# A change to a kernel

A Trainium2 kernel in raw Bass. Each change is traced through the code before it is run; then its result is given, and at the end why.

## The inputs

From the reference program:

~~~python
kernel_name = 'mk_conv_attn_hybrid_d2_conv_nhwc128_r2_5cfb89'
~~~

The reference program's inputs, by name, type and shape:

~~~text
x: float32 [2, 32, 32, 64]
L0_conv_norm1_g: float32 [64]
L0_conv_norm1_b: float32 [64]
L0_conv_qkv_w: float32 [64, 192]
L0_conv_qkv_b: float32 [192]
L0_conv_rpb: float32 [4, 13, 13]
L0_conv_proj_w: float32 [64, 64]
L0_conv_proj_b: float32 [64]
L0_conv_norm2_g: float32 [64]
L0_conv_norm2_b: float32 [64]
L0_conv_fc1_w: float32 [64, 256]
L0_conv_fc1_b: float32 [256]
L0_conv_fc2_w: float32 [256, 64]
L0_conv_fc2_b: float32 [64]
L1_attn_Wq: float32 [64, 512]
L1_attn_Wk: float32 [64, 512]
L1_attn_Wv: float32 [64, 512]
L1_attn_Wu: float32 [512, 64]
L1_attn_bu: float32 [64]
L1_ffn_ffn_w1: float32 [33, 19, 64, 256]
L1_ffn_ffn_b1: float32 [33, 19, 256]
L1_ffn_ffn_w2: float32 [33, 19, 256, 64]
L1_ffn_ffn_b2: float32 [33, 19, 64]
L1_ffn_wq: float32 [33, 19, 64, 64]
L1_ffn_wk: float32 [33, 19, 64, 64]
L1_ffn_wv: float32 [33, 19, 64, 64]
L1_ffn_wo: float32 [33, 19, 64, 64]
L1_ffn_attn_mask: bool [33, 19]
L1_ffn_ffn_mask: bool [33, 19]
~~~

## The kernel

This version passes the check below. Parts that the changes do not touch are left out, as marked.

~~~python
from contextlib import ExitStack
import numpy as np
import concourse.bass as bass
from concourse import mybir
F32 = mybir.dt.float32
F16 = mybir.dt.float16
I32 = mybir.dt.int32
U8 = mybir.dt.uint8
ALU = mybir.AluOpType
ACT = mybir.ActivationFunctionType
AX = mybir.AxisListType
P = 128
B, HH, WW, C = 2, 32, 32, 64
TOK = HH * WW
NT = TOK // P
BLK = 512
NB = TOK // BLK
EPS = 1e-5
# ... lines 19 to 26 left out
NH1 = 8
NPAIR = NH1 // 2
GRP = 8
QT = BLK // P
# ... lines 31 to 35 left out
NCTL = 12
# ... lines 37 to 42 left out
def key_chunks(t):
    first, rows, kind = window_keys(t)
# ... lines 45 to 55 left out
def build(nc, a, out):
    ctx = ExitStack()
    with ctx:
        def sb(name, shape, dt=F32):
            return ctx.enter_context(nc.sbuf_tensor(name, shape, dt))
        def sem(name):
            return ctx.enter_context(nc.semaphore(name))
        PS = ctx.enter_context(nc.psum_tensor("PS", [P, 8, 512], F32))
        LO, HI, OB, YB = PS[:, 4, :], PS[:, 5, :], PS[:, 6, :], PS[:, 7, :]
        ident = sb("ident", [P, P])
# ... lines 66 to 75 left out
        pb0 = sb("pb0", [P, C])
        fc1 = sb("fc1", [C, HID])
        fb1 = sb("fb1", [P, 2])
# ... lines 79 to 88 stand in the diff
        xsq = sb("xsq", [P, NT, C])
        mean = sb("mean", [P, NT])
        var = sb("var", [P, NT])
        rstd = sb("rstd", [P, NT])
# ... lines 93 to 97 left out
        aS = sb("aS", [P, B * TOK], F16)
# ... lines 99 to 105 left out
        V = sb("V", [P, B * NT, P])
# ... lines 107 to 109 left out
        kS = sb("kS", [P, 2, B * TOK], F16)
# ... lines 111 to 138 left out
        def part_of_PT(*shape):
            n, names = int(np.prod(shape)), "abcdef"[:len(shape)]
            used[0] += n
            return PTrow[:, used[0] - n:used[0]].rearrange(
                f"p ({' '.join(names)}) -> p {' '.join(names)}", **dict(zip(names, shape)))
        tall = part_of_PT(NH0 * REL, WW)[0:WW]
        tabs = [part_of_PT(NH0, n, WW) for n in (WIN, WIN + ROWS - 1, WIN)]
# ... lines 146 to 152 stand in the diff
        x_loaded = [sem(f"x_loaded_{img}") for img in range(B)]
        zeroed = sem("zeroed")
# ... lines 155 to 177 left out
        side_filled = sem("side_filled")
        side_drained = {"act": sem("side_drained_by_scalar"), "dve": sem("side_drained_by_vector")}
# ... lines 180 to 182 left out
        normed = sem("normed")
        biased = sem("nat_residual_biased")
        c1 = core("glob")
        weights_loaded = sem("glob_weights_loaded")
        weights_split = sem("glob_weights_split")
        piece_filled = sem("glob_piece_filled")
        piece_high = sem("glob_piece_high_made")
        piece_drained = sem("glob_piece_drained")
# ... lines 191 to 193 left out
        routed_filled = sem("routed_piece_filled")
        routed_high = sem("routed_high_made")
        routed_split = sem("routed_split")
# ... lines 197 to 210 left out
        N2 = dict(y=B * NB)
# ... lines 212 to 221 left out
        SIDE = []
        def plan(img, what, banks, who):
            for n, bank in enumerate(banks):
                SIDE.append(((what, img, n), bank, who[n]))
        for img in range(B):
            plan(img, "x", ((0, 1), (2, 3))[img], ("act", "dve"))
# ... lines 228 to 233 stand in the diff
            plan(img, "h", (b0, b1, b0, b1), ("act",) * 4)
            plan(img, "mlp", (b1,), ("dve",))
            plan(img, "a", (b0, b1), ("dve", "dve"))
        order = {key: n for n, (key, _, _) in enumerate(SIDE)}
        split = [key for key, _, _ in SIDE if key[0] in "qka"]
        def side_bank(key):
            return PS[:, SIDE[order[key]][1], :]
        def side_wait(e, key):
            n = order[key]
# ... lines 243 to 248 stand in the diff
        SUM_STEP = 38
        LN2_STEP, LN3_STEP = SUM_STEP + LN + 1, at_step["mlp", 0][1] + LN + 1
# ... lines 251 to 289 left out
        def bias_table(emit, copy, kind, *args):
# ... lines 291 to 293 left out
            for di in range(ROWS):
# ... lines 295 to 297 left out
                part = slice(WW * di, WW * (di + 1))
                emit(di, copy(tabs[kind][part, :, start - first:start - first + WIN, :], toff[:, :, r:r + WIN, :], *args))
# ... lines 300 to 320 stand in the diff
        def pieces_at(i, pair, last):
            return [m for m, t in enumerate(steps_of(pair, last)) if t == i]
        def pieces_before(i, pair, last):
            return sum(t < i for t in steps_of(pair, last))
# ... lines 325 to 379 left out
        def _(pe):
            def fill(key, mms):
                n = order[key]
                before = [m for m in range(n) if SIDE[m][1] == SIDE[n][1]]
                if before:
                    side_wait(pe, SIDE[before[-1]][0])
                mms(side_bank(key)).then_inc(side_filled, 1)
            def turn_norm(what, img, k, twice=False):
                pe.wait_ge(normed, k)
                for blk in range(NB):
# ... lines 390 to 397 stand in the diff
            def queries_keys(what, img):
                w = wqk0[:, "qk".index(what)].rearrange("c h l d -> c (h l d)")
                for blk in range(NB):
                    if what == "q":
                        side_wait(pe, ("x", img, blk))
# ... lines 403 to 405 left out
            def value_tiles(img):
                for n, tiles in enumerate((range(NT), range(NT, NT + 2))):
                    def go(bank):
                        for m, j in enumerate(tiles):
                            t0, k = VTILES[j]
                            mm = pe.matmul(bank[0:k, m * C:(m + 1) * C], xT[:, img, t0:t0 + k], wqkv[:, 2, :],
                                           start=True, stop=True)
                        return mm
                    fill(("v", img, n), go)
            def hidden(img, blk):
                side_wait(pe, ("y", img, blk))
# ... lines 417 to 420 left out
            def mlp(img, tiles):
                def go(bank):
                    for t in tiles:
                        for half in range(2):
                            mm = pe.matmul(bank[:, t * C:(t + 1) * C], G0[:, half, t * P:(t + 1) * P],
                                           fc2[:, half, :], start=(half == 0), stop=(half == 1))
                    return mm
                if tiles[0] == 0:
                    side_wait(pe, ("h", img, 3))
                if tiles[-1] == NT - 1:
# ... lines 431 to 436 stand in the diff
                bank, slot = 4 + j // 9, j % 9
                mm = pe.matmul(PS[0:WW, bank, slot * NH0 * REL:(slot + 1) * NH0 * REL],
# ... lines 439 to 448 left out
            side_wait(pe, ("k", 0, 0))
            side_wait(pe, ("v", 0, 1))
            pe.wait_ge(bias_masked, 1)
            pe.wait_ge(w_loaded, W_LOADS)
            def nat_score(u):
                T, h = u // NH0, u % NH0
                img, t = T // NT, T % NT
                first, rows, kind = window_keys(t)
# ... lines 457 to 500 left out
            for i in range(UN0 + LAG_PROJ - NH0 + 1):
# ... lines 502 to 509 left out
                if i == at_step["x", 1][0]:
                    turn_norm("x", 1, 2)
                if i == at_step["q", 1][0]:
                    queries_keys("q", 1)
                if i == at_step["k", 1][0]:
# ... lines 515 to 520 stand in the diff
                    hidden(0, 0)
                if i == at_step["H", 0][0]:
                    hidden(0, 1)
                if 0 <= i - at_step["mlp", 0][0] < NT // 2:
# ... lines 525 to 554 stand in the diff
                if i < MLP_STEPS:
                    k = NT // MLP_STEPS
                    mlp(1, range(k * i, k * i + k))
                if i == INPUT_STEP:
                    turn_norm("a", 1, 6, twice=True)
            def glob_pair(pair, steps=range(UP), cur=True, prev=True, last=False, beside=None):
                bu, bg, bp = (product(pair, k, pe) for k in (UP, GP, NPC))
                nxt = pair + 1 if isinstance(pair, int) else pe.snap(pair + 1)
# ... lines 563 to 565 left out
                for i in steps:
                    if cur:
                        if i in (0, UP // B):
                            pe.wait_ge(piece_drained, bp + (HALF if i == 0 else NPC))
                            pe.sem_inc(gate, 1)
                        if i >= 2 or prev:
                            pe.wait_ge(c1["exped"], bu + (i - 1))
                        lane, q0, k0 = i % 2, i // 2 * P, i // (UP // B) * TOK
# ... lines 574 to 580 stand in the diff
                    if live(u):
                        pe.wait_ge(c1["exped"], bu + (u + 1))
                        for half, bank, turned, drained in ((0, LO, "lo_turned", "lo_drained"),
# ... lines 584 to 592 left out
                    k = i - SUM - GRP * g
                    if live(g) and k < NT - 1:
                        if k == 0:
                            pe.wait_ge(c1["lo_drained"], bu + GRP * (g + 1))
# ... lines 597 to 604 stand in the diff
                                mm = pe.matmul(OB[cols, :], V[:, g % GP // 2 * NT + kt, cols],
                                               PT[:, g % 2, lane, kt, :], start=(kt == 0), stop=(kt == NT - 1))
                        if kt == NT - 1:
                            mm.then_inc(c1["out_summed"], 1)
                    for m in pieces_at(i, pair, last) if cur else ():
# ... lines 610 to 622 stand in the diff
                        if cur:
                            pe.wait_ge(piece_drained, bp + (HALF + pieces_before(i, pair, last)))
                        pe.sem_inc(gate, 1)
# ... lines 626 to 645 left out
            def show_row(bank=YB):
                pe.transpose(bank[0:1, 0:C], aT[:, 0:1], ident[0:C, 0:C]).then_inc(row_turned, 1)
            for i in range(PROJ + GRP * (GP - 1) - UP + 1):
                if i == STATE_STEPS[0]:
                    pe.wait_ge(c1["exped"], NPAIR * UP)
                    pe.wait_ge(normed, 3 * B + 1)
                    turn_state(0)
                    turn_state(1)
                if i == STATE_STEPS[1]:
                    pe.wait_ge(r3["lo_drained"], 1)
                    show_row(PS[:, 2, :])
                glob_pair(NPAIR, steps=(i,), cur=False)
            pe.wait_ge(normed, 3 * B + 2)
            turn_state(2)
# ... lines 660 to 671 stand in the diff
                            for lane in range(2):
                                t0 = lane * TOK + (blk * QT + j) * P
                                for part in range(2):
# ... lines 675 to 681 left out
                    m.then_inc(routed_filled, 1)
                pe.wait_ge(routed_split, bp + N_SPLIT)
# ... lines 684 to 697 left out
            def feed(nf, step, slot):
                base = lambda k: pe.snap(nf * k)
# ... lines 700 to 702 left out
                def piece(mms):
# ... lines 704 to 710 left out
                for blk in range(B * NB):
                    pe.wait_ge(ffn_split, bs + (3 + blk))
                    pe.sem_inc(gate, 1)
                    for half in range(2):
                        def go(bank):
                            for part in range(2):
                                m = pe.matmul(bank, w1S[:, part, half * P:(half + 1) * P],
                                              hS[:, blk * BLK:(blk + 1) * BLK], start=(part == 0), stop=(part == 1))
                            return m
# ... lines 720 to 742 left out
        def act_attention(act, s, base, ngroups):
            n = GRP * ngroups
            bu, bg = base(n), base(ngroups)
            for i in range(n + LAG_YD):
                if i < n:
# ... lines 748 to 750 left out
                    act.activation(prob[:, i % 3, :], scores2[i % 2], ACT.Exp, bias=negm[:, i % 4:i % 4 + 1],
                                   scale=1.0, accum_out=rsum[:, i % 4:i % 4 + 1]).then_inc(s["exped"], 1)
# ... lines 753 to 763 left out
        def _(act):
# ... lines 765 to 775 left out
            for n, sc in enumerate((HD0 ** -0.5, 1.0)):
                ins = act.activation(wqk0[:, n], wqkv[:, n].rearrange("c (h o d) -> c h o d", h=NH0, o=1)
                                     .to_broadcast([C + 1, NH0, 2, HD0]), ACT.Copy, scale=sc)
            ins.then_inc(heads_doubled, 1)
            def drain(key, out, func, **kw):
                act.wait_ge(side_filled, order[key] + 1)
                n = out.shape[0]
                ins = act.activation(out, side_bank(key)[0:n, :], func, **kw)
                ins.then_inc(*((side_high, 1) if key in split else (side_drained["act"], 1)))
            def drain_x(img, what, col):
                drain((what, img, 0), xT[0:C, img, 0:BLK], ACT.Identity, scale=norm[:, col:col + 1],
                      bias=norm[:, col + 1:col + 2])
            def drain_q(img):
                for blk in range(NB):
                    drain(("q", img, blk), q0S[:, img, 0, blk * BLK:(blk + 1) * BLK], ACT.Copy)
            def drain_k(img):
                for blk in range(NB):
                    drain(("k", img, blk), k0S[:, img, blk * BLK:(blk + 1) * BLK], ACT.Copy)
            def drain_h(img, blk):
                for half in range(2):
                    drain(("h", img, 2 * blk + half), G0[:, half, blk * BLK:(blk + 1) * BLK], ACT.Gelu,
                          bias=fb1[:, half:half + 1], scale=1.0)
            def drain_a(img):
# ... lines 799 to 804 stand in the diff
            drain_q(0)
            drain_k(0)
            bias_table(lambda di, ins: ins.then_inc(last_table_made, 1), act.activation, 2, ACT.Copy)
            for i in range(UN0 + LAG_DRAIN - NH0 + 1):
# ... lines 809 to 818 left out
                if 0 <= u < UN0 and u % 2 == 0:
                    act.wait_ge(c0["lo_turned"], u // 2 + 1)
                    nat_drain(act.activation, ACT.Copy, LO, u).then_inc(c0["lo_drained"], 1)
                if i >= LAG_DRAIN and (i - LAG_DRAIN) % NH0 == 0:
                    T = (i - LAG_DRAIN) // NH0
                    act.wait_ge(c0["out_summed"], T + 1)
                    act.activation(OT0[:, T % 2, :], OB[:, 0:P], ACT.Copy).then_inc(c0["out_drained"], 1)
                if i == at_step["x", 1][1]:
                    drain_x(1, "x", 0)
                if i == at_step["q", 1][1]:
# ... lines 829 to 834 stand in the diff
                    drain_h(0, 0)
                if i == at_step["H", 0][1]:
# ... lines 837 to 844 stand in the diff
                                         bank[:, 0:half * P].rearrange("p (t c) -> p t c", t=half), ACT.Copy)
                else:
                    dst = kS[:, lane] if what == "k" else qS[:, 0, lane]
                    ins = act.activation(dst[:, blk * BLK:(blk + 1) * BLK], bank, ACT.Copy,
# ... lines 849 to 858 stand in the diff
                if i == INPUT_STEP:
                    drain_a(1)
            def glob_pair(pair, steps=range(UP), cur=True, prev=True, last=False, beside=None):
                bu, bg, bp = (product(pair, k, act) for k in (UP, GP, NPC))
                def live(index):
                    return cur if index >= 0 else prev
                for i in steps:
                    if cur:
# ... lines 867 to 869 left out
                        act.activation(prob[:, i % 4, :], scores2[i % 2], ACT.Exp, bias=negm[:, i % 4:i % 4 + 1],
                                       scale=1.0, accum_out=sums[:, i // GRP, (i % GRP) // 2, i % 2:i % 2 + 1])\
# ... lines 872 to 878 stand in the diff
                    if live(u):
                        g, lane, qt = u // GRP, u % 2, (u % GRP) // 2
                        act.wait_ge(c1["lo_turned"], bu + (u + 1))
                        act.activation(PT[:, g % 2, lane, 0:4, qt * P:(qt + 1) * P],
                                       LO.rearrange("p (k q) -> p k q", k=4), ACT.Copy).then_inc(c1["lo_drained"], 1)
                    g = (i - OUT_DRAIN) // GRP
                    if (i - OUT_DRAIN) % GRP == 0 and live(g):
                        act.wait_ge(c1["out_summed"], bg + (g + 1))
                        act.activation(OT[:, g % 2, :], OB, ACT.Copy).then_inc(c1["out_drained"], 1)
# ... lines 888 to 894 left out
            for i in range(OUT_DRAIN + GRP * (GP - 1) - UP + 1):
                glob_pair(NPAIR, steps=(i,), cur=False)
                if i == STATE_STEPS[0]:
                    drain_state(0, PS[:, 0, :])
            drain_state(1, LO)
            def high_state(made, pieces):
# ... lines 901 to 903 left out
                for n in range(pieces):
                    toks = slice(n * size, (n + 1) * size)
                    act.activation(hS[0:C, toks], aT[:, toks], ACT.Copy).then_inc(made, 1)
            def attend(na, step, slot):
                base = lambda k: act.snap(na * k)
                high_state(routed_high, 2)
                act.wait_ge(attn_loaded, base(48) + 48)
# ... lines 911 to 919 stand in the diff
                blo = act.snap(nf * (B * NB))
                act.wait_ge(ffn_loaded, act.snap(nf * 80) + 80)
                for rows in (slice(0, C), slice(C, P)):
                    act.activation(w1S[rows, 0], w1s[:, :], ACT.Copy).then_inc(ffn_high, 1)
# ... lines 924 to 930 left out
                for two, bank in enumerate((LO, HI)):
                    act.wait_ge(ffn_out_filled, act.snap(nf * 2) + (two + 1))
                    act.activation(aT[:, 2 * two * BLK:(2 * two + 1) * BLK], bank[0:C, :], ACT.Identity,
                                   bias=b2s[0:C, 0:1], scale=1.0).then_inc(rf["lo_drained"], 1)
            scan(act, attend, feed, None)
        @block.gpsimd
        def _(pool):
            chain = [0]
            def link(ins):
                chain[0] += 1
                ins.then_inc(pool_chain, 1)
                pool.wait_ge(pool_chain, chain[0])
# ... lines 943 to 945 left out
            for base in (-(WW - 1 + WIN - 1), 1 - (WIN - 1)):
                link(pool.affine_select(out=shift[:, :, :], in_=shift[:, :, :], compare_op=ALU.not_equal, fill=1.0,
                                        base=base, pattern=[[0, 2], [1, WW]], channel_multiplier=1))
# ... lines 949 to 965 left out
            def power(k):
                pool.wait_ge(ln_chain, k * LN)
                pool.tensor_tensor(rstd[:, :], var[:, :], minus_half[:, :], ALU.pow).then_inc(rstd_made, 1)
# ... lines 969 to 973 left out
            pool.sem_inc(zeroed, 1)
            link(pool.iota(count_i[:, :], [[1, NSTEP]], base=0, channel_multiplier=0))
            link(pool.tensor_copy(steps4[:, :], count_i[:, :]))
            link(pool.tensor_copy(opfrac[:, :], count_i[:, 0:NOPS]))
# ... lines 978 to 992 stand in the diff
        def dve_attention(dve, s, base, ngroups, y_out):
            n = GRP * ngroups
            bu, bg = base(n), base(ngroups)
# ... lines 996 to 1019 left out
        def _(dve):
            def bc(v, k=NT):
                return v.rearrange("p (t o) -> p t o", o=1).to_broadcast([P, k, C])
            def rows(v, k=NT):
                return v.rearrange("p (o c) -> p o c", o=1).to_broadcast([P, k, C])
            def moment(k, x, n):
                buf = xn[:, (k - 1) % 2]
                if n:
                    dve.wait_ge(ln_chain, (k - 1) * LN + n)
                if n == 0:
                    ins = dve.tensor_reduce(mean[:, :], x, AX.X, ALU.add)
                elif n == 1:
                    ins = dve.tensor_scalar(mean[:, :], mean[:, :], 1.0 / C, None, ALU.mult)
                elif n == 2:
                    ins = dve.tensor_tensor(buf, x, bc(mean[:, :]), ALU.subtract)
                elif n == 3:
                    ins = dve.tensor_tensor(xsq[:, :, :], buf, buf, ALU.mult)
                elif n == 4:
                    ins = dve.tensor_reduce(var[:, :], xsq[:, :, :], AX.X, ALU.add)
                else:
                    ins = dve.tensor_scalar(var[:, :], var[:, :], 1.0 / C, EPS, ALU.mult, ALU.add)
                ins.then_inc(ln_chain, 1)
            def moments(k, x):
                for n in range(LN):
                    moment(k, x, n)
            def divide(k, twice=False):
# ... lines 1046 to 1053 stand in the diff
                dve.wait_ge(side_filled, order[key] + 1)
                return side_bank(key)
            def tiles_of(img):
                return slice(img * NT, (img + 1) * NT)
            def drain_x(img, what, col):
                bank = filled((what, img, 1))
                dve.tensor_scalar(xT[0:C, img, BLK:TOK], bank[0:C, :], norm[:, col:col + 1], norm[:, col + 1:col + 2],
                                  ALU.mult, ALU.add).then_inc(side_drained["dve"], 1)
            def split_bank(key):
                dve.wait_ge(side_high, split.index(key) + 1)
# ... lines 1064 to 1074 left out
            def drain_v(img):
                for m, tiles in enumerate((range(NT), range(NT, NT + 2))):
                    bank = filled(("v", img, m))
                    t0, full, k = tiles[0], len(tiles) - 1, VTILES[tiles[-1]][1]
                    for p, lo, n in ((P, 0, full), (k, full, 1)):
                        ins = dve.tensor_copy(
# ... lines 1081 to 1133 left out
            for i in range(UN0 + 3):
# ... lines 1135 to 1183 left out
                if i == at_step["y", 0][1]:
                    drain_x(0, "y", 2)
                if i == at_step["mlp", 0][1]:
                    add_mlp(0)
                if 0 < i - at_step["mlp", 0][1] <= LN:
                    moment(4, xall[:, tiles_of(0), :], i - at_step["mlp", 0][1] - 1)
                if i == LN3_STEP:
                    divide(4, twice=True)
                if i == at_step["a", 0][1]:
# ... lines 1193 to 1200 stand in the diff
                    ins = dve.tensor_copy(V[:, blk * QT + half:(blk + 1) * QT, :],
                                          bank[:, half * P:].rearrange("p (t c) -> p t c", t=half))
                elif what == "k":
                    low = kS[C:P, lane, toks]
                    ins = dve.scalar_tensor_tensor(low, bank[C:P, :], scales[0], low, ALU.mult, ALU.subtract)
                else:
                    ins = dve.scalar_tensor_tensor(qS[:, 1, lane, toks], bank, scales[1], qS[:, 0, lane, toks],
                                                   ALU.mult, ALU.subtract)
                ins.then_inc(done, 1)
# ... lines 1210 to 1219 stand in the diff
                if 0 <= i - ADD_STEP < LN // 2:
                    for n in range(2):
                        moment(6, xall[:, tiles_of(1), :], 2 * (i - ADD_STEP) + n)
# ... lines 1223 to 1227 left out
            def glob_pair(pair, steps=range(UP), cur=True, prev=True, last=False, beside=None):
                bu, bg, bp, bw = (product(pair, k, dve) for k in (UP, GP, NPC, 3 * GP))
                def live(index):
                    return cur if index >= 0 else prev
                for i in steps:
                    if cur:
                        dve.wait_ge(c1["scored"], bu + (i + 1))
                        dve.tensor_reduce(negm[:, i % 4:i % 4 + 1], scores2[i % 2], AX.X, ALU.max, negate=True)\
                           .then_inc(c1["maxed"], 1)
# ... lines 1237 to 1243 stand in the diff
                        dve.wait_ge(c1["hi_turned"], bu + (u + 1))
                        dve.tensor_copy(PT[:, g % 2, lane, 4:8, qt * P:(qt + 1) * P],
                                        HI.rearrange("p (k q) -> p k q", k=4)).then_inc(c1["hi_drained"], 1)
                    g = (i - Y_DRAIN) // GRP
                    if (i - Y_DRAIN) % GRP == 0 and live(g):
# ... lines 1249 to 1252 left out
                        dve.tensor_tensor(yw[:, :, :, :], YB.rearrange("p (t l c) -> p t l c", t=QT, l=2),
                                          weight[:, slot].rearrange("p t (l o) -> p t l o", o=1)
                                          .to_broadcast([P, QT, 2, C]), ALU.mult).then_inc(c1["y_drained"], 1)
                        part = x2[:, slot * QT:(slot + 1) * QT, :]
                        dve.wait_ge(c1["y_drained"], bg + (g + 1))
                        dve.tensor_tensor(part, part, yw[:, :, 0, :], ALU.add).then_inc(weighed, 1)
                        dve.wait_ge(weighed, bw + (3 * g + 2))
                        dve.tensor_tensor(part, part, yw[:, :, 1, :], ALU.add).then_inc(weighed, 1)
# ... lines 1261 to 1267 stand in the diff
            with dve.Fori(1, NPAIR - 1) as pair:
                glob_pair(pair)
            glob_pair(NPAIR - 1, last=True)
            cn = [0]
            def link(ins):
                cn[0] += 1
                ins.then_inc(codes_made, 1)
                dve.wait_ge(codes_made, cn[0])
# ... lines 1276 to 1281 left out
            def choose(now, bank=YB):
                base = now * NCTL
                n = [0]
                def link(ins):
                    n[0] += 1
                    ins.then_inc(ctl_chain, 1)
                    dve.wait_ge(ctl_chain, base + n[0])
# ... lines 1289 to 1325 left out
            def low_state(high, done, base, pieces):
                size = B * TOK // pieces
                for n in range(pieces):
                    toks = slice(n * size, (n + 1) * size)
                    dve.wait_ge(high, base + (n + 1))
                    dve.tensor_tensor(hS[C:P, toks], aT[:, toks], hS[0:C, toks], ALU.subtract).then_inc(done, 1)
            def attend(na, step, slot):
                base = lambda k: dve.snap(na * k)
                by, bp = base(N2["y"]), base(N_SPLIT)
                low_state(routed_high, routed_split, bp, 2)
                twice = ws[:, :, :].rearrange("c n (o d) -> c n o d", o=1).to_broadcast([C, 3, 2, C])
# ... lines 1337 to 1345 stand in the diff
                        dve.tensor_copy(aT[:, lane * TOK + g * BLK:lane * TOK + (g + 1) * BLK], YB[0:C, :])\
                           .then_inc(c2["y_drained"], 1)
                dve_attention(dve, c2, base, 2, y_out)
            def feed(nf, step, slot):
                bhi = dve.snap(nf * (B * NB))
                bs = dve.snap(nf * N_FSPLIT)
                for n, rows in enumerate((slice(0, C), slice(C, P))):
                    dve.wait_ge(ffn_high, bs + (1 + n))
                    dve.tensor_tensor(w1S[rows, 1], w1s[:, :], w1S[0:C, 0], ALU.subtract).then_inc(ffn_split, 1)
# ... lines 1355 to 1366 left out
            for blk in range(B * NB):
                which, bank = (("lo", LO), ("hi", HI))[blk % 2]
                dve.wait_ge(re[which + "_filled"], blk // 2 + 1)
                part = x2[:, blk * QT:(blk + 1) * QT, :]
# ... lines 1371 to 1373 left out
        def _(sp):
            x_tok = a["x"].rearrange("b i j c -> (b i j) c").rearrange("(g p) c -> p g c", p=P)
            for img in range(B):
                tiles = slice(img * NT, (img + 1) * NT)
# ... lines 1378 to 1384 left out
            sp.wait_ge(zeroed, 1)
            def load(dst, src, **kw):
                sp.dma_start(dst, src, **kw).then_inc(w_loaded, 16)
# ... lines 1388 to 1393 left out
            sp.dma_start(mask8[:, 0, :, :], a["L1_ffn_attn_mask"].rearrange("(o s) n -> o s n", o=1)).then_inc(late_loaded, 16)
            sp.dma_start(mask8[:, 1, :, :], a["L1_ffn_ffn_mask"].rearrange("(o s) n -> o s n", o=1)).then_inc(late_loaded, 16)
            for n, name in enumerate(("L1_attn_Wq", "L1_attn_Wk", "L1_attn_Wv")):
# ... lines 1397 to 1405 stand in the diff
                n = sp.value_load(control[0:1, bass.ds(slot, 1), 1:2], min_val=0, max_val=NOPS - 1)
                return lambda name: a["L1_ffn_" + name][bass.ds(step, 1), bass.ds(n, 1)]
            def attend(na, step, slot):
                w = of(step, slot)
                for dst, name in ((ws[:, 0, :], "wk"), (ws[:, 1, :], "wq"), (ws[:, 2, :], "wv")):
                    sp.dma_start(dst, w(name).rearrange("s n c d -> (s n c) d")).then_inc(attn_loaded, 16)
# ... lines 1412 to 1414 left out
            def feed(nf, step, slot):
                w = of(step, slot)
                sp.dma_start(w1s[:, :], w("ffn_w1").rearrange("s n c d -> (s n c) d")).then_inc(ffn_loaded, 16)
# ... lines 1418 to 1447 left out
~~~

## The check

Each version is built for the chip and then run in the instruction-level simulator with its race detector on. The run must end, and the outputs must be finite and agree with the reference within bounds. A version can fail by a data race, a semaphore race, a deadlock, NaN or inf, wrong values, a read of memory that it has not written, or a refusal by the build. The simulator fills memory that was never written with NaN and refuses most reads of bytes that still belong to an earlier tile. The race detector takes semaphore waits and drains, with what follows from them, as order. Queue order serves between TensorE's matmuls and transposes, except in the row-tile case below; on another engine it does not order a compute instruction's write after an earlier compute instruction's read, whatever the distance. It also counts as data races, when nothing orders them, two engines on one PSUM bank and 32-partition quadrant, reads included; two matmuls from different row tiles of one tiling mode into one bank and quadrant; and two Pool instructions in which different Q7 cores both read or both write the same 16 partitions, the cores being counted from each operand's start partition. A wait on an engine's compute instruction covers its earlier compute instructions. Most reads of SBUF or PSUM bytes last written under another tensor's name are refused, padding included.

## Change 1, to the kernel above

~~~diff
--- before.py
+++ after.py
@@ -79,10 +79,12 @@
         fc2 = sb("fc2", [P, 2, C])
         fb2 = sb("fb2", [P, C])
         bu1 = sb("bu1", [P, C])
+        wu0 = sb("wu0", [P, NPAIR, C])
         wu1 = sb("wu1", [P, NPAIR, 2, C])
         w1 = sb("w1", [P, 3, NH1, C])
-        wqk = sb("wqk", [P, 2, 2, NH1, 2, C], F16)
-        wv1 = sb("wv1", [P, 2, NH1 * C], F16)
+        wT = sb("wT", [P, 3, NPAIR, 2, C])
+        mix = sb("mix", [P, NPAIR, 2, C])
+        wqk = sb("wqk", [P, 2, NH1, 2, C], F16)
         xall = sb("xall", [P, B * NT, C])
         x2 = sb("x2", [P, B * NT, C])
         xn = sb("xn", [P, 2, NT, C])
@@ -146,7 +148,6 @@
         PT0 = part_of_PT(2 * NH0, 3, P)
         used[0] = 2 * NT * BLK
         G0 = part_of_PT(2, TOK)
-        xn2 = part_of_PT(NT, 2, C)
         xT = part_of_PT(B, TOK)[0:C + 1]
         V0 = part_of_PT(B, NT + 2, NH0, 32)
         gate = sem("gate")
@@ -228,6 +229,9 @@
             plan(img, "q", (2, 3), ("dve", "dve"))
             plan(img, "k", ((0, 1), (2, 3))[img], ("dve", "dve"))
             plan(img, "v", (2, 3), ("dve", "dve"))
+        plan(0, "wT", (2, 3, 2), ("act",) * 3)
+        plan(0, "mix", (3, 2), ("act",) * 2)
+        plan(0, "wu", (3,), ("act",))
         for img in range(B):
             b0, b1 = ((2, 3), (6, 7))[img]
             plan(img, "y", (b0, b1), ("act", "dve"))
@@ -243,6 +247,7 @@
             who = SIDE[n][2]
             e.wait_ge(side_drained[who], sum(w == who for _, _, w in SIDE[:n + 1]))
         at_step = {("x", 1): (9, 10), ("q", 1): (12, 13), ("k", 1): (15, 16), ("v", 1): (19, 20),
+                   ("wT", 0): (24, 25), ("wk", 0): (27, 28), ("mix", 0): (30, 31), ("wu", 0): (33, 34),
                    ("y", 0): (47, 48), ("h", 0): (49, 50), ("H", 0): (51, 52), ("mlp", 0): (53, 57),
                    ("a", 0): (65, 66)}
         LN1_STEP = 1
@@ -300,21 +305,16 @@
         UP, GP = 2 * B * GRP, 2 * B
         TURN, SUM, PROJ = 3, 12, 21
         DRAIN, OUT_DRAIN, Y_DRAIN = 2, 18, 22
-        PIECES = []
-        for img in range(B):
-            PIECES += [(what, lane, img * NB + b) for what in ("k", "q") for lane in range(2) for b in range(NB)]
-            PIECES += [("v", None, img * NB + b) for b in range(NB)]
+        PIECES = [("q", lane, img * NB + b) for img in range(B) for lane in range(2) for b in range(NB)]
         NPC = len(PIECES)
         HALF = NPC // B
+        ROUTED = [(what, lane, b) for what in ("k", "q") for lane in range(2) for b in range(NB)]
+        ROUTED += [("v", None, b) for b in range(NB)]
         STATE_STEPS = (2, 4)
-        common_steps = [1, 2, 3, 4, 7, 8, 9, 10, 11, 12] + [16, 17, 18, 19, 20, 24, 25, 26, 27, 28]
-        N_SPLIT, N_FSPLIT = 4 + HALF, 2 + B * NB
-        first_steps = [8, 8, 9, 9, 10, 10, 11, 11, 12, 13] + common_steps[HALF:]
+        common_steps = [1, 3, 8, 10] + [17, 19, 24, 26]
+        N_SPLIT, N_FSPLIT = 4 + len(ROUTED), 2 + B * NB
+        first_steps = [8, 9, 10, 11] + common_steps[HALF:]
         MLP_STEPS, ADD_STEP, DIVIDE_STEP, INPUT_STEP = 4, 3, 6, 7
-        EARLY = 6
-        SHARED = sum(t < SUM for t in first_steps)
-        def bank_of(pair, m):
-            return OB if isinstance(pair, int) and pair == 0 and m < SHARED and m % 2 == 0 else YB
         def steps_of(pair, last):
             steps = first_steps if isinstance(pair, int) and pair == 0 else common_steps
             return steps[:HALF] if last else steps
@@ -390,8 +390,7 @@
                     def tr(bank):
                         for j in range(QT):
                             t = blk * QT + j
-                            n, src = (P, xn2[:, t].rearrange("p l c -> p (l c)")) if twice \
-                                else (C, xn[:, (k - 1) % 2, t, :])
+                            n, src = (P, V[:, img * NT + t, :]) if twice else (C, xn[:, (k - 1) % 2, t, :])
                             m = pe.transpose(bank[0:n, j * P:(j + 1) * P], src, ident[:, :])
                         return m
                     fill((what, img, blk), tr)
@@ -431,6 +430,34 @@
                     go(side_bank(("mlp", img, 0))).then_inc(side_filled, 1)
                 else:
                     go(side_bank(("mlp", img, 0)))
+            def turn_weights(n):
+                def go(bank):
+                    for pair in range(NPAIR):
+                        m = pe.transpose(bank[:, pair * P:(pair + 1) * P],
+                                         w1[:, n, 2 * pair:2 * pair + 2, :].rearrange("p h c -> p (h c)"), ident[:, :])
+                    return m
+                fill(("wT", 0, n), go)
+            def mix_weights(lane):
+                rows = slice(C * lane, C * lane + C)
+                for n in range(2):
+                    side_wait(pe, ("wT", 0, n))
+                def go(bank):
+                    for pair in range(NPAIR):
+                        m = pe.matmul(bank[:, pair * C:(pair + 1) * C],
+                                      wT[rows, 0, pair].rearrange("p a c -> p (a c)"), wT[rows, 1, pair, 0, :],
+                                      start=True, stop=True)
+                    return m
+                fill(("mix", 0, lane), go)
+            def fold_values():
+                side_wait(pe, ("wT", 0, 2))
+                def go(bank):
+                    for pair in range(NPAIR):
+                        for lane in range(2):
+                            rows = slice(C * lane, C * lane + C)
+                            m = pe.matmul(bank[rows, pair * C:(pair + 1) * C], wT[rows, 2, pair, 0, :],
+                                          wu0[rows, pair, :], start=True, stop=True)
+                    return m
+                fill(("wu", 0, 0), go)
             pe.wait_ge(rpb_loaded, 16)
             pe.wait_ge(consts_made, 1)
             for j in range(WW):
@@ -515,6 +542,17 @@
                     queries_keys("k", 1)
                 if i == at_step["v", 1][0]:
                     value_tiles(1)
+                if i == at_step["wT", 0][0]:
+                    pe.wait_ge(weights_loaded, 16 * 8)
+                    turn_weights(0)
+                    turn_weights(1)
+                if i == at_step["wk", 0][0]:
+                    turn_weights(2)
+                    mix_weights(0)
+                if i == at_step["mix", 0][0]:
+                    mix_weights(1)
+                if i == at_step["wu", 0][0]:
+                    fold_values()
                 if i == at_step["y", 0][0]:
                     turn_norm("y", 0, 3)
                 if i == at_step["h", 0][0]:
@@ -525,30 +563,19 @@
                     mlp(0, range(2 * (i - at_step["mlp", 0][0]), 2 * (i - at_step["mlp", 0][0]) + 2))
                 if i == at_step["a", 0][0]:
                     turn_norm("a", 0, 4, twice=True)
-            pe.wait_ge(weights_loaded, 16 * 8)
             pe.wait_ge(weights_split, 1)
             def project(pair, n, bank):
-                what, lane, blk = PIECES[n]
-                if what == "v":
-                    for j in range(QT):
-                        t = blk * QT + j
-                        for part in range(2):
-                            m = pe.matmul(bank[:, j * P:(j + 1) * P], aS[:, t * P:(t + 1) * P],
-                                          wv1[:, part, bass.ds(pair * P, P)], start=(part == 0), stop=(part == 1))
-                else:
-                    for part in range(2):
-                        w = wqk[:, "qk".index(what), part, bass.ds(pair * 2 + lane, 1), :, :]
-                        m = pe.matmul(bank, w.rearrange("p h a c -> p (h a c)"), aS[:, blk * BLK:(blk + 1) * BLK],
-                                      start=(part == 0), stop=(part == 1))
+                _, lane, blk = PIECES[n]
+                for part in range(2):
+                    w = wqk[:, part, bass.ds(pair * 2 + lane, 1), :, :]
+                    m = pe.matmul(bank, w.rearrange("p h a c -> p (h a c)"), aS[:, blk * BLK:(blk + 1) * BLK],
+                                  start=(part == 0), stop=(part == 1))
                 m.then_inc(piece_filled, 1)
             pe.wait_ge(c0["biased"], UN0)
             side_wait(pe, ("a", 0, 1))
             for n in range(HALF):
-                if n == EARLY:
-                    turn_norm("y", 1, 5)
-                if n >= 4:
-                    pe.wait_ge(piece_drained, n - 3)
-                project(0, n, PS[:, n % 4, :])
+                project(0, n, PS[:, n, :])
+            turn_norm("y", 1, 5)
             hidden(1, 0)
             hidden(1, 1)
             def rest_of_stage1(i):
@@ -574,7 +601,7 @@
                         for part in range(2):
                             for j in range(NB):
                                 mm = pe.matmul(scores2[i % 2][:, j * BLK:(j + 1) * BLK], qS[:, part, lane, q0:q0 + P],
-                                               kS[:, lane, k0 + j * BLK:k0 + (j + 1) * BLK],
+                                               aS[:, k0 + j * BLK:k0 + (j + 1) * BLK],
                                                start=(part == 0), stop=(part == 1))
                         mm.then_inc(c1["scored"], 1)
                     u = i - TURN
@@ -597,8 +624,6 @@
                             pe.wait_ge(c1["hi_drained"], bu + GRP * (g + 1))
                             if g >= 1 or prev:
                                 pe.wait_ge(c1["out_drained"], bg + g)
-                            else:
-                                pe.wait_ge(piece_drained, HALF + SHARED)
                         for kt in (k, k + 1)[:2 if k == NT - 2 else 1]:
                             for lane in range(2):
                                 cols = slice(64 * lane, 64 * lane + 64)
@@ -610,13 +635,12 @@
                         if isinstance(pair, int) and pair == 0 and m == 0:
                             side_wait(pe, ("a", 1, 0))
                             side_wait(pe, ("a", 1, 1))
-                        two = isinstance(pair, int) and pair == 0 and 1 <= m < SHARED
-                        pe.wait_ge(piece_drained, bp + (HALF + m - 1 if two else HALF + m))
+                        pe.wait_ge(piece_drained, bp + (HALF + m))
                         g = (i - PROJ - 1) // GRP
                         if not pieces_at(i - 1, pair, last) and live(g):
                             pe.wait_ge(c1["y_drained"], bg + (g + 1))
                         pe.sem_inc(gate, 1)
-                        project(pair if m < HALF else nxt, (HALF + m) % NPC, bank_of(pair, m))
+                        project(pair if m < HALF else nxt, (HALF + m) % NPC, YB)
                     g = (i - PROJ) // GRP
                     if (i - PROJ) % GRP == 0 and live(g):
                         pe.wait_ge(c1["out_drained"], bg + (g + 1))
@@ -660,12 +684,12 @@
             turn_state(3)
             def attend(na, step, slot):
                 base = lambda k: pe.snap(na * k)
-                bp, bf, by = base(N_SPLIT), base(HALF), base(N2["y"])
-                for n in range(HALF):
+                bp, bf, by = base(N_SPLIT), base(len(ROUTED)), base(N2["y"])
+                for n in range(len(ROUTED)):
                     if n == 0 or n >= 4:
                         pe.wait_ge(routed_split, bp + (4 if n == 0 else 4 + n - 3))
                         pe.sem_inc(gate, 1)
-                    what, lane, blk = PIECES[n]
+                    what, lane, blk = ROUTED[n]
                     bank = PS[:, n % 4, :]
                     if what == "v":
                         for j in range(QT):
@@ -799,6 +823,22 @@
                 for blk in range(NB):
                     t0 = img * TOK + blk * BLK
                     drain(("a", img, blk), aS[:, t0:t0 + BLK], ACT.Copy)
+            def drain_weights(n):
+                drain(("wT", 0, n), wT[:, n].rearrange("p n a c -> p (n a c)"), ACT.Copy)
+            def drain_mix(lane):
+                bank = side_bank(("mix", 0, lane))
+                act.wait_ge(side_filled, order["mix", 0, lane] + 1)
+                act.activation(mix[:, :, lane, :], bank[:, 0:NPAIR * C].rearrange("p (n c) -> p n c", n=NPAIR),
+                               ACT.Copy, scale=float(C ** 0.5)).then_inc(side_drained["act"], 1)
+            def drain_values():
+                bank = side_bank(("wu", 0, 0))
+                act.wait_ge(side_filled, order["wu", 0, 0] + 1)
+                act.wait_ge(zeroed, 2)
+                for lane in range(2):
+                    rows = slice(C * lane, C * lane + C)
+                    ins = act.activation(wu1[rows, :, lane, :],
+                                         bank[rows, 0:NPAIR * C].rearrange("p (n c) -> p n c", n=NPAIR), ACT.Copy)
+                ins.then_inc(side_drained["act"], 1)
             drain_x(0, "x", 0)
             act.wait_ge(bias_masked, 1)
             bias_table(lambda di, ins: ins.then_inc(tables_made, 1), act.activation, 0, ACT.Copy)
@@ -829,6 +869,16 @@
                     drain_q(1)
                 if i == at_step["k", 1][1]:
                     drain_k(1)
+                if i == at_step["wT", 0][1]:
+                    drain_weights(0)
+                    drain_weights(1)
+                if i == at_step["wk", 0][1]:
+                    drain_weights(2)
+                    drain_mix(0)
+                if i == at_step["mix", 0][1]:
+                    drain_mix(1)
+                if i == at_step["wu", 0][1]:
+                    drain_values()
                 if i == at_step["y", 0][1]:
                     drain_x(0, "y", 2)
                 if i == at_step["h", 0][1]:
@@ -837,8 +887,8 @@
                     drain_h(0, 1)
                 if i == at_step["a", 0][1]:
                     drain_a(0)
-            def high_part(n, bank, scales=(C ** -0.25, C ** -0.25), made=piece_high):
-                what, lane, blk = PIECES[n]
+            def high_part(piece, bank, scales=(None, 1.0 / C), made=piece_high):
+                what, lane, blk = piece
                 if what == "v":
                     half = QT // 2
                     ins = act.activation(V[:, blk * QT:blk * QT + half, :],
@@ -849,10 +899,9 @@
                                          scale=scales["kq".index(what)])
                 ins.then_inc(made, 1)
             for n in range(HALF):
-                if n == EARLY:
-                    drain_x(1, "y", 2)
                 act.wait_ge(piece_filled, n + 1)
-                high_part(n, PS[:, n % 4, :])
+                high_part(PIECES[n], PS[:, n, :])
+            drain_x(1, "y", 2)
             drain_h(1, 0)
             drain_h(1, 1)
             def rest_of_stage1(i):
@@ -872,7 +921,7 @@
                            .then_inc(c1["exped"], 1)
                     for m in pieces_at(i, pair, last) if cur else ():
                         act.wait_ge(piece_filled, bp + (HALF + m + 1))
-                        high_part((HALF + m) % NPC, bank_of(pair, m))
+                        high_part(PIECES[(HALF + m) % NPC], YB)
                     if beside:
                         beside(i)
                     u = i - DRAIN
@@ -911,9 +960,9 @@
                 twice = ws[:, :, :].rearrange("c n (o d) -> c n o d", o=1).to_broadcast([C, 3, 2, C])
                 for rows in (slice(0, C), slice(C, P)):
                     act.activation(wsS[rows, 0], twice, ACT.Copy).then_inc(routed_high, 1)
-                for n in range(HALF):
-                    act.wait_ge(routed_filled, base(HALF) + (n + 1))
-                    high_part(n, PS[:, n % 4, :], (1.0, C ** -0.5), routed_high)
+                for n, piece in enumerate(ROUTED):
+                    act.wait_ge(routed_filled, base(len(ROUTED)) + (n + 1))
+                    high_part(piece, PS[:, n % 4, :], (1.0, C ** -0.5), routed_high)
                 act_attention(act, c2, base, 2)
                 act.wait_ge(c2["y_drained"], base(N2["y"]) + N2["y"])
             def feed(nf, step, slot):
@@ -978,15 +1027,10 @@
             link(pool.tensor_scalar(opfrac[:, :], opfrac[:, :], 1 / 64, None, ALU.mult))
             link(pool.tensor_scalar(steps4[:, :], steps4[:, :], 4.0, None, ALU.mult))
             pool.sem_inc(consts_made, 1)
-            pool.wait_ge(weights_loaded, 16 * 8)
-            twice = [w1[:, n].rearrange("p h (o c) -> p h o c", o=1).to_broadcast([P, NH1, 2, C]) for n in range(2)]
-            for n in range(2):
-                link(pool.tensor_copy(wqk[:, n, 0], twice[n]))
-            wv = w1[:, 2].rearrange("p h c -> p (h c)")
-            link(pool.tensor_copy(wv1[:, 0, :], wv))
-            for n in range(2):
-                link(pool.tensor_tensor(wqk[:, n, 1], twice[n], wqk[:, n, 0], ALU.subtract))
-            link(pool.tensor_tensor(wv1[:, 1, :], wv, wv1[:, 0, :], ALU.subtract))
+            side_wait(pool, ("mix", 0, 1))
+            twice = mix[:, :, :, :].rearrange("p n l (o c) -> p (n l) o c", o=1).to_broadcast([P, NH1, 2, C])
+            link(pool.tensor_copy(wqk[:, 0], twice))
+            link(pool.tensor_tensor(wqk[:, 1], twice, wqk[:, 0], ALU.subtract))
             pool.sem_inc(weights_split, 1)
             for k in range(3, 3 * B + 3):
                 power(k)
@@ -1046,8 +1090,9 @@
                 dve.wait_ge(rstd_made, k)
                 buf = xn[:, (k - 1) % 2]
                 if twice:
-                    dve.tensor_tensor(xn2[:, :, 0, :], buf, bc(rstd[:, :]), ALU.mult)
-                    dve.tensor_tensor(xn2[:, :, 1, :], buf, bc(rstd[:, :]), ALU.mult).then_inc(normed, 1)
+                    tiles = tiles_of(0 if k == 4 else 1)
+                    dve.tensor_tensor(V[:, tiles, 0:C], buf, bc(rstd[:, :]), ALU.mult)
+                    dve.tensor_tensor(V[:, tiles, C:P], buf, bc(rstd[:, :]), ALU.mult).then_inc(normed, 1)
                 else:
                     dve.tensor_tensor(buf, buf, bc(rstd[:, :]), ALU.mult).then_inc(normed, 1)
             def filled(key):
@@ -1193,8 +1238,8 @@
                     drain_a(0)
             add_projection(1)
             moments(5, xall[:, tiles_of(1), :])
-            def low_part(n, bank, scales=(C ** -0.25, C ** -0.25), done=piece_drained):
-                what, lane, blk = PIECES[n]
+            def low_part(piece, bank, scales=(None, 1.0 / C), done=piece_drained):
+                what, lane, blk = piece
                 toks = slice(blk * BLK, (blk + 1) * BLK)
                 if what == "v":
                     half = QT // 2
@@ -1210,10 +1255,9 @@
             for n in range(HALF):
                 if n == 3:
                     divide(5)
-                if n == EARLY:
-                    drain_x(1, "y", 2)
                 dve.wait_ge(piece_high, n + 1)
-                low_part(n, PS[:, n % 4, :])
+                low_part(PIECES[n], PS[:, n, :])
+            drain_x(1, "y", 2)
             def rest_of_stage1(i):
                 if i == ADD_STEP:
                     add_mlp(1)
@@ -1237,7 +1281,7 @@
                     for m in pieces_at(i - 1, pair, last) if cur else ():
                         if len(pieces_at(i - 1, pair, last)) == 1:
                             dve.wait_ge(piece_high, bp + (HALF + m + 1))
-                            low_part((HALF + m) % NPC, bank_of(pair, m))
+                            low_part(PIECES[(HALF + m) % NPC], YB)
                     u = i - DRAIN - 1
                     if live(u):
                         g, lane, qt = u // GRP, u % 2, (u % GRP) // 2
@@ -1261,7 +1305,7 @@
                     for m in pieces_at(i, pair, last) if cur else ():
                         if len(pieces_at(i, pair, last)) > 1:
                             dve.wait_ge(piece_high, bp + (HALF + m + 1))
-                            low_part((HALF + m) % NPC, bank_of(pair, m))
+                            low_part(PIECES[(HALF + m) % NPC], YB)
                     if beside:
                         beside(i)
             glob_pair(0, prev=False, beside=rest_of_stage1)
@@ -1337,9 +1381,9 @@
                 for n, rows in enumerate((slice(0, C), slice(C, P))):
                     dve.wait_ge(routed_high, bp + (3 + n))
                     dve.tensor_tensor(wsS[rows, 1], twice, wsS[0:C, 0], ALU.subtract).then_inc(routed_split, 1)
-                for n in range(HALF):
+                for n, piece in enumerate(ROUTED):
                     dve.wait_ge(routed_high, bp + (4 + n + 1))
-                    low_part(n, PS[:, n % 4, :], (1.0, C ** -0.5), routed_split)
+                    low_part(piece, PS[:, n % 4, :], (1.0, C ** -0.5), routed_split)
                 def y_out(g, bg):
                     for lane in range(2):
                         dve.wait_ge(c2["y_filled"], by + (2 * g + lane + 1))
@@ -1397,9 +1441,8 @@
                 for part in range(2):
                     sp.dma_start(w1[part * C:(part + 1) * C, n].rearrange("p h c -> p (h c)"), a[name])\
                       .then_inc(weights_loaded, 16)
-            sp.wait_ge(zeroed, 2)
             for lane in range(2):
-                sp.dma_start(wu1[lane * C:(lane + 1) * C, :, lane, :],
+                sp.dma_start(wu0[lane * C:(lane + 1) * C, :, :],
                              a["L1_attn_Wu"].rearrange("(n l p) c -> l p n c", l=2, p=C)[lane])\
                   .then_inc(weights_loaded, 16)
             def of(step, slot):
~~~

### Trace

1. Inventory, in diff order.
   - Buffers: adds `wu0`, `wT`, `mix`; `wqk` halves; `wv1` and `xn2` go, so `xT` and `V0` slide down inside PTrow.
   - Plan: six side entries, wT in banks 2,3,2, mix in 3,2, wu in 3, all drained by ACT at steps 25 to 34.
   - Tables: PIECES falls to 8 q pieces, HALF=4, NPC=8; ROUTED holds the old ten; SHARED, EARLY and `bank_of` go.
   - PE: `turn_norm` reads V; new weight folds; project handles q only; the scores' moving operand becomes `aS`; several piece waits go.
   - ACT: drains of wT, mix and wu1; new scales.
   - Pool: splits `mix` instead of `w1`.
   - DVE: `divide` writes V; `low_part` takes a piece.
   - SP: loads `wu0`, and the `zeroed` wait goes.

2. Space. Freed: wqk 8192→4096 and wv1 2048, 6144 B. Added: wu0 1024, wT 6144, mix 2048, 9216 B. Net growth is 3072 B per partition. The total cannot be formed from the printed lines.

3. PTrow. G0 stays at 8192..10239; xT moves from 11264 to 10240. This half is PT's slot 1, first written by ACT at u=8, step 10. `hidden(1,1)`, the last xT read, precedes pair 0 on PE, and before their PT copies ACT waits `lo_turned` and DVE, whose copies land on xT, waits `hi_turned`. MLP reads of G0 end at step 3. Nothing live is overlapped.

4. Side order. Does the fill order match SIDE? PE fills wT0 and wT1 (24), wT2 and mix0 (27), mix1 (30), wu (33), after v1 at 19 and before y0 at 47: the planned order. `key[0] in "qka"` is a substring test; "wT", "mix" and "wu" all miss, so `drain` increments `side_drained["act"]`. ACT counts: x0=1, x1=2, wT=3..5, mix=6,7, wu=8, y0=9. ACT issues them in that order.

5. Bank reuse. wT0 in bank 2 waits for v(1,0), wT2 for wT0, mix0 in bank 3 for wT1, mix1 in bank 2 for wT2, wu for mix0, through `side_wait(pe, SIDE[before[-1]][0])`. Each drain is one step after its fill, so no cycle appears.

6. Row tiles. mix lanes contract rows 0..63 and 64..127, but into banks 3 and 2. In `fold_values` both row halves write bank 3: lane 0 outputs partitions 0..63, lane 1 64..127, thus different quadrants. The Trainium skill's PSUM page confines the collision to one bank and quadrant. mix0 (rows 0..63) and wu lane 1 (rows 64..127) share bank 3, but the mix0 drain wait stands between them.

7. Weight algebra. A transpose of `w1[:, n, 2*pair:2*pair+2]` gives rows (lane,d) and columns (a,c), as w1's rows are loaded twice. mix = lhsT.T@rhs has rows c_q (doubled) and columns c_k: Wq·Wkᵀ. Projection with that stationary gives Σ mix[c_q,c_k]·a[c_q], the query to dot with `a`. Scale: mix carries 8, the drain 1/64, together 1/8, equal to the old C^-0.25 squared. Both `high_part` and `low_part` take `scales[1]` for q. Is `aS` laid out like kS? The projection weights are doubled in rows and the routed `hS` visibly holds high in 0:C and low in C:P; the DVE half of `drain_a` is left out. The old projection already needed high plus low there with doubled weights, which is exactly what the scores need.

8. Values. wu' = Wv·Wu per head lands at `wu1[rows, :, lane, :]`, where Wu used to go, and V holds `a` in both column halves. (P·a)(Wv·Wu) equals (P·a·Wv)Wu. Sound.

9. wu1 order. Pool clears it; ACT waits `zeroed` 2, then writes both lanes. The old Pool waited for 8 weight loads at this spot, and those needed `zeroed` 2, so the second increment lies before. The PE's later reads: the old cover was `weights_loaded`. Now `y(0,1)` in bank 3 has wu as its last user, so `fill` waits for act count 8. That closes the wu1 read.

10. Pool. `side_wait(pool, ("mix", 0, 1))` is act count 7, at ACT step 31. Could this hold up `power(3)` for too long? Moments for y0 begin at step 39, later; power 1 and 2 cannot come after, since the remaining loop starts at 3. Both `link` calls wait for completion, so cores do not conflict. `twice` is [P,8,2,C] with head n*2+l, matching `pair * 2 + lane`. PE still waits `weights_split`.

11. V as a source. DVE `divide(4)` writes tiles 0..7 and `divide(6)` tiles 8..15, the second write raising `normed`. PE waits `normed` 4 and 6 in `turn_norm` before any read; the sum at step 12 uses image 0, and image 1 only from g=2. Routed writes of V wait on `routed_filled` or on ACT after it, past all PE reads. No race.

12. Removed waits before `turn_norm("y", 1, 5)`. Banks 6 and 7 have no earlier SIDE user, so `fill` waits for nothing there, while nat used OB and YB. Formerly `piece_drained` ≥ 1 and 2 came first. Now `normed` ≥ 5 stands: DVE raises it at n==3, after `add_projection(1)` and after waiting `piece_high` ≥ 3, which covers ACT's nat drains of OB. The order survives.

13. Prelude. Pieces 0..3 go to banks 0..3 once each. Step 0 overwrites banks 0,1 and step 1 banks 2,3; `piece_drained` ≥ bp+HALF = 4 at i=0 covers all four low parts.

14. Main pieces. Pair 0 steps 8..11: m=0 waits for both a(1) drains, then count 4; m=1 waits 5, which DVE gives in step 9 after `scored` 10, already issued by PE that step. No deadlock. At i=16 the need is 8; m=3 at step 11 is finished by DVE in step 12. The removed OB wait at step 12: OB's last side user is a(1,0), awaited at step 8, and no piece uses OB now.

15. YB in later pairs. Y fills at 5, 13, 21, 29. Piece 1: g=-21//8=-3, awaiting the fill at 29 of the pair before. Pieces 8, 17, 24: g=-2, -1, 0, awaiting 5, 13, 21. The Y fill at 5 waits bp+4+2, at 29 bp+4+8. Bank turns are kept. qS for the next image-0 queries is rewritten from step 17, after the last image-0 read at 15; `piece_filled` orders it. Last pair: four pieces, and i=16 asks bp+8, reached.

16. Routed part. `len(ROUTED)`=10 and N_SPLIT=14, the old numbers and order; kS is still written and read there. SP's dropped wait concerned only wu1 among printed uses.

17. Weighing. No fault stands. The riskiest new accesses are the wu1 reads, closed by bank 3's reuse wait in step 9, and the y(1) fill of banks 6 and 7, closed by `normed` 5. What remains open is the unseen SBUF total with 3 KiB more. The forecast is a pass.

Verdict before the run: it passes the check (chance of passing: 83 in 100).

### Result

The version passed the check.

## Why change 1 passed

A near version produced NaN or inf:

~~~text
NonfiniteError: PS has 65536 nan elements, 100%
~~~

From that version to this one:

~~~diff
--- before.py
+++ after.py
@@ -1091,5 +1091,5 @@
                 buf = xn[:, (k - 1) % 2]
                 if twice:
-                    tiles = tiles_of((k - 1) // 3 if k <= 3 * B else 0)
+                    tiles = tiles_of(0 if k == 4 else 1)
                     dve.tensor_tensor(V[:, tiles, 0:C], buf, bc(rstd[:, :]), ALU.mult)
                     dve.tensor_tensor(V[:, tiles, C:P], buf, bc(rstd[:, :]), ALU.mult).then_inc(normed, 1)
~~~

The change removes `xn2` and stages both normalised images in `V`, so the DVE writer and the PE reader must agree on the tile range. `turn_norm("a", 0, 4, twice=True)` reads `V[:, img * NT + t, :]`, tiles 0 to 7; the call for image 1 waits for `normed` 6 and reads tiles 8 to 15. `tiles = tiles_of(0 if k == 4 else 1)` gives exactly those ranges.

The near version used `(k - 1) // 3 if k <= 3 * B else 0`. With B = 2 that is 3 // 3 = 1 for k = 4 and 5 // 3 = 1 for k = 6, so both calls write tiles 8 to 15. No printed line writes tiles 0 to 7 before PE transposes them, and `normed` counts up normally. By the check's rule, memory never written holds NaN.

Four transposes of `[P, P]` fill one bank, 128 × 512 = 65536 elements, which matches "65536 nan elements, 100%". The message names no bank; likely it is bank 2, the first filled by `("a", 0, 0)`.

The folded weights keep their scale too: 8 in the `mix` drain times 1/64 in the q drain is 1/8, the old C^-0.25 squared.

On a chip. No chip run of this version is shown, and a pass in the simulator leaves that open.

The trace in hindsight. The forecast was right. Step 11 decides the point that the near version breaks: it puts `divide(4)` on tiles 0 to 7 and `divide(6)` on tiles 8 to 15 and matches both to the `normed` waits of 4 and 6. Step 17 nevertheless named the `wu1` reads and banks 6 and 7 as riskiest.

Step 7 rested partly on left-out lines, the DVE half of `drain_a`, and step 2 could not form the SBUF total. The pass settles these for the build and simulator: the 3072 extra bytes fit, and neither the `aS` layout nor the `wu1` order fails the check.

To carry over. When a change stages data in an existing buffer through an index computed from a call counter, evaluate that index for every call made and match each range to what the reader takes. A semaphore that counts correctly does not show that the right tiles were written.
